# A change to a kernel

A Trainium2 kernel in raw Bass. Each change is traced through the code before it is run; then its result is given, and at the end why.

## The inputs

From the reference program:

~~~python
kernel_name = 'mk_macaron_d1_jaxref_r8_2dfe1f'
_drawn_inputs = setup_inputs
def setup_inputs(seed: int=0):
    np.random.seed(seed)
    _w = jnp.asarray
    def _L0_attn_setup():
        import jax, jax.numpy as jnp
        import numpy as np
        HEADS = 16
        DIM_HEAD = 64
        SEG = 64
        THETA = 10000.0
        NEG_INF = -1e+30
        def _rotate_half(t):
            t2 = t.reshape(*t.shape[:-1], t.shape[-1] // 2, 2)
            return jnp.stack((-t2[..., 1], t2[..., 0]), axis=-1).reshape(t.shape)
        key = jax.random.key(seed)
        ks = jax.random.split(key, 4)
        b, n, d = (2, 512, 128)
        dim_inner = HEADS * DIM_HEAD
        seq = jax.random.normal(ks[0], (b, n, d), dtype=jnp.float32)
        g_norm = jnp.ones((d,), dtype=jnp.float32)
        W_qkv = jax.random.normal(ks[1], (d, 3 * dim_inner), dtype=jnp.float32) * d ** (-0.5)
        W_out = jax.random.normal(ks[2], (dim_inner, d), dtype=jnp.float32) * dim_inner ** (-0.5)
        pm = jax.random.normal(ks[3], (2, HEADS, 16, DIM_HEAD), dtype=jnp.float32) * 0.02
        return {'seq': seq, 'g_norm': g_norm, 'W_qkv': W_qkv, 'W_out': W_out, 'pm': pm}
    _L0_attn_in = _L0_attn_setup()
    def _L0_ffn_setup():
        import jax, jax.numpy as jnp
        import numpy as np
        D_MODEL = 128
        N_EXPERTS = 8
        TOP_K = 2
        HIDDEN = 4 * D_MODEL
        key = jax.random.key(seed)
        ks = jax.random.split(key, 6)
        B, S = (2, 256)
        x = jax.random.normal(ks[0], (B, S, D_MODEL), dtype=jnp.float32)
        shared_w1 = jax.random.normal(ks[1], (HIDDEN, D_MODEL), dtype=jnp.float32) * 0.02
        shared_w2 = jax.random.normal(ks[2], (D_MODEL, HIDDEN), dtype=jnp.float32) * 0.02
        experts_w1 = jax.random.normal(ks[3], (N_EXPERTS, HIDDEN, D_MODEL), dtype=jnp.float32) * 0.02
        experts_w2 = jax.random.normal(ks[4], (N_EXPERTS, D_MODEL, HIDDEN), dtype=jnp.float32) * 0.02
        gate_w = jax.random.normal(ks[5], (N_EXPERTS, D_MODEL), dtype=jnp.float32) * 0.02
        return {'x': x, 'shared_w1': shared_w1, 'shared_w2': shared_w2, 'experts_w1': experts_w1, 'experts_w2': experts_w2, 'gate_w': gate_w}
    _L0_ffn_in = _L0_ffn_setup()
    _d = {'L0_attn_seq': _L0_attn_in['seq'], 'L0_attn_g_norm': _L0_attn_in['g_norm'], 'L0_attn_W_qkv': _L0_attn_in['W_qkv'], 'L0_attn_W_out': _L0_attn_in['W_out'], 'L0_attn_pm': _L0_attn_in['pm'], 'L0_ffn_shared_w1': _L0_ffn_in['shared_w1'], 'L0_ffn_shared_w2': _L0_ffn_in['shared_w2'], 'L0_ffn_experts_w1': _L0_ffn_in['experts_w1'], 'L0_ffn_experts_w2': _L0_ffn_in['experts_w2'], 'L0_ffn_gate_w': _L0_ffn_in['gate_w']}
    _x0 = _d['L0_attn_seq']
    _d['L0_attn_seq'] = jax.random.normal(jax.random.fold_in(jax.random.key(seed), 1), (8, 256, 128), dtype=_x0.dtype)
    del _x0
    return _d
def setup_inputs(seed=0):
    import zlib
    import numpy as np
    out = dict(_drawn_inputs(seed))
    spreads = {'L0_attn_g_norm': (1.0, 0.2)}
    factors = {'L0_attn_pm': 31.897}
    for name, (base, spread) in spreads.items():
        noise = np.random.default_rng([zlib.crc32(name.encode()), seed]).standard_normal(out[name].shape)
        drawn = base * np.exp(spread * noise) if base else spread * noise
        out[name] = jnp.asarray(drawn.astype(out[name].dtype))
    for name, factor in factors.items():
        out[name] = (out[name] * factor).astype(out[name].dtype)
    return out
~~~

## The kernel

This version passes the check below. Parts that the changes do not touch are left out, as marked.

~~~python
from contextlib import ExitStack
import concourse.bass as bass
from concourse import mybir
F32 = mybir.dt.float32
F32R = mybir.dt.float32r
BF16 = mybir.dt.bfloat16
ALU = mybir.AluOpType
ACT = mybir.ActivationFunctionType
AX_X = mybir.AxisListType.X
P = 128
N = 512
NT = N // P
HEADS, DH, SEG, PM = 16, 64, 64, 16
HP = HEADS // 2
PAIRS = HP * NT
KEYS = P + PM
OWN = (0, P + 2 * PM)
PERSISTENT = slice(P, P + 2 * PM)
EXPERTS = 8
FE = 1 + EXPERTS
FJ = 4
FC = FE * FJ
LN_EPS = 1e-5
RMS_EPS = 2.0 ** -23
MASKED = -1e30
QK_COLS = 3 * DH
Q_AT = 2 * FE
K_AT = Q_AT + HP * QK_COLS // N
V_AT = K_AT + HP * QK_COLS // N
OUT_AT = V_AT + 2
BLOCKS = OUT_AT + 2
STAGES = 8
LAG = 3
SR = 4
HR = 3
PR = 3
LEAD = 6
UNITS = 4 * HP
T_LAG, AV_LAG = 2, 3
O_LAG = NT - 1 + AV_LAG
W_LAG = O_LAG + 2
SLOTS = NT * (HP - 1) + W_LAG + 1
PREP = {"stats": 0, "rstd": 1, "rms": 2, "rms_rstd": 3, "x_hat": 5, "transpose": 9, "split": 9,
        "logits": 13, "copy": 13, "compare": 14, "ties": 15, "rank": 16, "chosen": 17, "centre": 18,
        "tanh": 19, "gates": 20, "gates_t": 24, "gates_split": 24}
FINISH = {"transpose": 0, "add": 0}
def macaron(nc, x_in, weights, gate_w, g_norm, pm_k, pm_v, rotary, x_out):
    groups = x_in.shape[0] - 1
    ctx = ExitStack()
    with ctx:
        def sb(name, shape, dt=F32):
            return ctx.enter_context(nc.sbuf_tensor(name, shape, dt))
        def sem(name):
            return ctx.enter_context(nc.semaphore(name))
        w_hi = sb("w_hi", [P, BLOCKS * N], F32R)
        w_lo = sb("w_lo", [P, BLOCKS * N], F32R)
        values = sb("values", [P, NT, HEADS * DH])
        k_diag = [sb(f"k_diag{i}", [P, NT, 2 * KEYS]) for i in range(2)]
        hidden = sb("hidden", [P, SR, N])
        h_hi = sb("h_hi", [P, HR, N], F32R)
        h_lo = sb("h_lo", [P, HR, N], F32R)
        scratch = sb("scratch", [P, 4 * N])
        gate_cols = [scratch[:, i * N:(i + 1) * N] for i in range(2)]
        gated = [scratch[:, (2 + i) * N:(3 + i) * N] for i in range(2)]
# ... lines 65 to 70 left out
        norm_hi = [sb(f"norm_hi{i}", [P, N], F32R) for i in range(3)]
        norm_lo = [sb(f"norm_lo{i}", [P, N], F32R) for i in range(3)]
        gates_t = [sb(f"gates_t{i}", [DH, N], F32R) for i in range(2)]
        x1 = sb("x1", [P, NT, P])
        x2 = sb("x2", [P, NT, P])
        x3 = sb("x3", [P, NT, P])
        x_hat = sb("x_hat", [P, NT, P])
        acc = sb("acc", [P, N])
# ... lines 79 to 86 left out
        pick = sb("pick", [DH, EXPERTS], F32R)
# ... lines 88 to 96 left out
        minus_half = sb("minus_half", [P, NT])
# ... lines 98 to 109 left out
        warm = sb("warm", [P, 1])
        bank = [ctx.enter_context(nc.psum_tensor(f"bank{i}", [P, N], F32)) for i in range(8)]
# ... lines 112 to 114 left out
        split_hi, split_lo = sem("split_hi"), sem("split_lo")
        consts_pool, consts_act, consts_dve, pool_self = sem("consts_pool"), sem("consts_act"), sem("consts_dve"), sem("pool_self")
        hid_made, hid_silu, hid_hi_act, hid_hi_pool, hid_lo = (
            sem("hid_made"), sem("hid_silu"), sem("hid_hi_act"), sem("hid_hi_pool"), sem("hid_lo"))
        down_done, y_used, gcols_made, gcols_copied, acc_added = (
            sem("down_done"), sem("y_used"), sem("gcols_made"), sem("gcols_copied"), sem("acc_added"))
        side_made, side_used = sem("side_made"), sem("side_used")
# ... lines 122 to 126 left out
        v_made, v_copied, proj_made, rot_mul, q_ready, k_ready, k_added, rstd_self = (
            sem("v_made"), sem("v_copied"), sem("proj_made"), sem("rot_mul"), sem("q_ready"), sem("k_ready"),
            sem("k_added"), sem("rstd_self"))
# ... lines 130 to 134 left out
        o_hi, o_lo, wout_done, yatt_copied = sem("o_hi"), sem("o_lo"), sem("wout_done"), sem("yatt_copied")
        def w1(part, e, j):
            return part[:, 2 * e * N + j * P:2 * e * N + (j + 1) * P]
        def w2(part, e, j):
            return part[:, (2 * e + 1) * N + j * P:(2 * e + 1) * N + (j + 1) * P]
        def wait(eng, s, value):
            if not isinstance(value, int) or value > 0:
                eng.wait_ge(s, value)
        def wait_apart(eng, *waits):
            for s, v in waits:
                wait(eng, s, v)
            eng.sem_inc(passed, 1)
        def program(eng, ffn, attention, prep, finish, start):
            start()
            prep(None, role=0, n=0, r=0, m=0, src=x1, loads=1)
            ffn(None, f=0, role=0, m=0, first=True)
            finish(None, role=0, m=3, count=0, g=0)
            prep(None, role=1, n=1, r=0, m=4, src=x2)
            def beside_first_attention(slot):
                prep(slot - 4, role=0, n=2, r=1, m=5, src=x1, loads=2)
            attention(a=0, m=4, beside=beside_first_attention)
            with eng.Fori(0, groups - 1) as g:
                def beside_first_ffn(slot):
                    finish(slot - 4, role=1, m=10 * g + 8, count=g, g=g)
                    prep(slot - 6, role=2, n=3 * g + 3, r=2 * g + 2, m=10 * g + 9, src=x3)
                ffn(beside_first_ffn, f=2 * g + 1, role=0, m=10 * g + 5, first=False)
                def beside_second_ffn(slot):
                    finish(slot - 5, role=0, m=10 * g + 12, count=2 * g + 1, g=g)
                    prep(slot - 6, role=1, n=3 * g + 4, r=g + 1, m=10 * g + 13, src=x2)
                    prep(slot - 11, role=0, n=3 * g + 5, r=2 * g + 3, m=10 * g + 14, src=x1, loads=g + 3)
                ffn(beside_second_ffn, f=2 * g + 2, role=2, m=10 * g + 9, first=False)
                def beside_attention(slot):
                    finish(slot - 3, role=2, m=10 * g + 17, count=2 * g + 2, g=g)
                attention(a=g + 1, m=10 * g + 13, beside=beside_attention)
            g = groups - 1
            finish(None, role=1, m=10 * g + 8, count=g, g=g)
            prep(None, role=2, n=3 * g + 3, r=2 * g + 2, m=10 * g + 9, src=x3)
            ffn(None, f=2 * g + 1, role=2, m=10 * g + 9, first=False)
            finish(None, role=2, m=10 * g + 12, count=2 * g + 1, g=g)
        def steps_of(slot, schedule):
            return [step for step, at in schedule.items() if slot is None or at == slot]
# ... lines 176 to 200 left out
        def _(pe):
            def split3(out, lhs_hi, lhs_lo, rhs_hi, rhs_lo, start, stop):
                nc.tensor.matmul(out, lhs_hi, rhs_hi, start=start, stop=False)
                nc.tensor.matmul(out, lhs_hi, rhs_lo, start=False, stop=False)
                return nc.tensor.matmul(out, lhs_lo, rhs_hi, start=False, stop=stop)
            def start():
                pe.wait_ge(consts_pool, 1)
                pe.wait_ge(consts_dve, 1)
            def ffn(beside, f, role, m, first):
                for c in range(FC + LAG):
                    if c < FC:
                        e, j = divmod(c, FJ)
                        if c == 0:
                            pe.wait_ge(side_used, m + 1)
                        if first and j == 0:
                            pe.wait_ge(split_lo, blocks_before(e + 1))
                        if j == 0 and e >= 1:
                            if e == 1:
                                pe.wait_ge(side_used, m + 3)
                            wait(pe, gcols_copied, EXPERTS * f + e - 1)
                            nc.tensor.matmul(bank[6][:], pick[:, e - 1:e].broadcast_to([DH, P]),
                                             gates_t[role // 2][:], start=True, stop=True).then_inc(gcols_made, 1)
                        wait(pe, hid_silu, FC * f + c - 3)
                        split3(bank[c % 4][:], w1(w_hi, e, j), w1(w_lo, e, j), norm_hi[role][:],
                               norm_lo[role][:], True, True).then_inc(hid_made, 1)
                    if c >= LAG:
                        d = c - LAG
                        e, j = divmod(d, FJ)
                        if j == 0:
                            wait(pe, y_used, FE * f + max(e - 1, 0))
                        pe.wait_ge(hid_lo, FC * f + d + 1)
                        split3(bank[4 + e % 2][:], w2(w_hi, e, j), w2(w_lo, e, j), h_hi[:, d % HR, :],
                               h_lo[:, d % HR, :], j == 0, j == FJ - 1).then_inc(down_done, 1)
                    if beside:
                        beside(c)
            def attention(a, m, beside):
                xh, xl = norm_hi[1], norm_lo[1]
                pe.wait_ge(side_used, m + 1)
                if isinstance(a, int):
                    pe.wait_ge(split_lo, BLOCKS)
                for v in range(2 * NT):
                    t, half = divmod(v, 2)
                    if v >= 2:
                        pe.wait_ge(v_copied, 2 * NT * a + v - 1)
                    cols = slice((V_AT + half) * N, (V_AT + half + 1) * N)
                    rows = slice(t * P, (t + 1) * P)
                    split3(bank[v % 2][:], xh[:, rows], xl[:, rows], w_hi[:, cols], w_lo[:, cols],
                           True, True).then_inc(v_made, 1)
                def project(w):
                    hp, j = divmod(w, 4)
                    if w < 2:
                        pe.wait_ge(v_copied, 2 * NT * a + 2 * NT)
# ... lines 253 to 268 left out
                def transpose(s):
                    pe.wait_ge(p_ready, PAIRS * a + s + 1)
                    if s >= 1:
                        pe.wait_ge(t_copied, PAIRS * a + s)
                    for h in range(2):
                        nc.tensor.transpose(bank[4][:, h * P:(h + 1) * P], probs[s % PR][:, OWN[h]:OWN[h] + P], ident[:])
                    nc.tensor.transpose(bank[4][0:6 * PM, 2 * P:3 * P], pm_parts[:, s % 2, :].bitcast(F32),
                                        ident[:]).then_inc(t_made, 1)
# ... lines 277 to 297 left out
                for s in range(SLOTS):
# ... lines 299 to 303 left out
                        transpose(s - T_LAG)
                    if 0 <= s - AV_LAG < PAIRS:
                        weigh_values(s - AV_LAG)
                    if s >= W_LAG and (s - W_LAG) % NT == 0:
                        times_w_out((s - W_LAG) // NT)
                    beside(s)
            def prep(slot, role, n, r, m, src, loads=None):
                for step in steps_of(slot, PREP):
                    if step == "transpose":
                        pe.wait_ge(xhat_ready, n + 1)
                        wait(pe, side_used, m)
                        for t in range(NT):
                            last = nc.tensor.transpose(side[:, t * P:(t + 1) * P], x_hat[:, t, :], ident[:])
                        last.then_inc(side_made, 1)
                    if step == "logits" and role != 1:
                        pe.wait_ge(side_used, m + 1)
                        for t in range(NT):
                            rows = slice(t * P, (t + 1) * P)
                            last = split3(side[:, t * EXPERTS:(t + 1) * EXPERTS], norm_hi[role][:, rows],
                                          norm_lo[role][:, rows], gate_hi[:], gate_lo[:], True, True)
                        last.then_inc(side_made, 1)
                    if step == "gates_t" and role != 1:
                        pe.wait_ge(gates_ready, r + 1)
                        pe.wait_ge(side_used, m + 2)
                        for t in range(NT):
                            last = nc.tensor.transpose(side[0:EXPERTS, t * P:(t + 1) * P], gates[:, t, :], ident[:])
                        last.then_inc(side_made, 1)
            def finish(slot, role, m, count, g):
                for step in steps_of(slot, FINISH):
                    if step == "transpose":
                        if role == 1:
                            pe.wait_ge(yatt_copied, count + 1)
                        else:
                            pe.wait_ge(acc_added, EXPERTS * (count + 1))
                        pe.wait_ge(side_used, m)
                        for t in range(NT):
                            last = nc.tensor.transpose(side[:, t * P:(t + 1) * P], acc[:, t * P:(t + 1) * P], ident[:])
                        last.then_inc(side_made, 1)
            program(nc.tensor, ffn, attention, prep, finish, start)
        @block.scalar
        def _(act):
            def split_block(b, blk):
                slot = b % (STAGES - 2)
                act.wait_ge(ld_w[slot], 16 * (b // (STAGES - 2) + 1))
                nc.scalar.activation(w_hi[:, blk * N:(blk + 1) * N], stage(values, slot), ACT.Copy).then_inc(split_hi, 1)
            order = split_order()
            def start():
                act.wait_ge(ld_small, 16 * 4)
                nc.scalar.activation(gate_hi[:], gate_raw[:], ACT.Copy)
                act.wait_ge(consts_pool, 2)
                nc.scalar.activation(pick[:], pick_raw[:], ACT.Copy)
                act.wait_ge(ld_pmv, 16)
                nc.scalar.activation(pmv_sb[:], x_hat_stage(values), ACT.Copy).then_inc(consts_act, 1)
                for b in range(blocks_before(1)):
                    split_block(b, order[b])
            def ffn(beside, f, role, m, first):
                for c in range(FC + LAG):
                    if first and c % FJ == 0 and c < FC:
                        e = c // FJ
                        for b in range(blocks_before(e + 1), blocks_before(e + 2)):
                            split_block(b, order[b])
                    if c < FC:
                        act.wait_ge(hid_made, FC * f + c + 1)
                        wait(act, hid_lo, FC * f + c - SR + 1)
                        nc.scalar.activation(hidden[:, c % SR, :], bank[c % 4][:], ACT.Silu).then_inc(hid_silu, 1)
                        if c == FC - 1 and (role == 2 or first):
                            nc.scalar.activation(warm[:], minus_half[:, 0:1], ACT.Exp)
                    d = c - 1
                    if 0 <= d < FC and d % 2 == 1:
                        act.wait_ge(hid_silu, FC * f + d + 1)
                        wait(act, down_done, FC * f + d - HR + 1)
                        nc.scalar.activation(h_hi[:, d % HR, :], hidden[:, d % SR, :], ACT.Copy).then_inc(hid_hi_act, 1)
                    if c % FJ == 0 and 1 <= c // FJ < FE:
                        e = c // FJ
                        act.wait_ge(gcols_made, EXPERTS * f + e)
                        wait(act, y_used, FE * f + e - 1)
                        nc.scalar.activation(gate_cols[e % 2], bank[6][:], ACT.Copy).then_inc(gcols_copied, 1)
                    if beside:
                        beside(c)
            def attention(a, m, beside):
                for v in range(2 * NT):
                    t, half = divmod(v, 2)
                    act.wait_ge(v_made, 2 * NT * a + v + 1)
                    nc.scalar.activation(values[:, t, half * N:(half + 1) * N], bank[v % 2][:],
                                         ACT.Copy).then_inc(v_copied, 1)
                def exps(s):
                    act.wait_ge(max_ready, PAIRS * a + s + 1)
                    if s >= PR:
                        act.wait_ge(t_made, PAIRS * a + s - PR + 1)
# ... lines 393 to 412 left out
                for s in range(SLOTS):
# ... lines 414 to 420 left out
                        copy_transposed(s - T_LAG)
                    if s >= O_LAG and (s - O_LAG) % NT == 0 and (s - O_LAG) // NT < HP:
                        copy_output((s - O_LAG) // NT)
                    beside(s)
                act.wait_ge(wout_done, HP * (a + 1))
                nc.scalar.activation(acc[:], bank[6][:], ACT.Copy).then_inc(yatt_copied, 1)
            def prep(slot, role, n, r, m, src, loads=None):
                for step in steps_of(slot, PREP):
                    if step == "split":
                        act.wait_ge(side_made, m + 1)
                        scale = g_col[:, 0:1] if role == 1 else 1.0
                        nc.scalar.activation(norm_hi[role][:], side[:], ACT.Copy, scale=scale).then_inc(norm_hi_ready, 1)
                    if step == "tanh" and role != 1:
                        act.wait_ge(centred_ready, r + 1)
                        nc.scalar.activation(tanhs[:], centred[:], ACT.Tanh).then_inc(tanh_ready, 1)
                    if step == "gates_split" and role != 1:
                        act.wait_ge(side_made, m + 3)
                        nc.scalar.activation(gates_t[role // 2][0:EXPERTS, :], side[0:EXPERTS, :],
                                             ACT.Copy).then_inc(gates_hi_ready, 1)
            def finish(slot, role, m, count, g):
                pass
            program(nc.scalar, ffn, attention, prep, finish, start)
        @block.vector
        def _(dve):
            order = split_order()
            def split_block(b, blk):
                slot = b % (STAGES - 2)
                dve.wait_ge(split_hi, b + 1)
                cols = slice(blk * N, (blk + 1) * N)
                nc.vector.tensor_tensor(w_lo[:, cols], stage(values, slot), w_hi[:, cols].bitcast(F32),
                                        ALU.subtract).then_inc(split_lo, 1)
            def start():
                dve.wait_ge(consts_act, 1)
                nc.vector.tensor_tensor(gate_lo[:], gate_raw[:], gate_hi[:].bitcast(F32), ALU.subtract)
                low = slice(64, 96)
                nc.vector.tensor_tensor(pmv_sb[low], x_hat_stage(values)[low], pmv_sb[low].bitcast(F32),
                                        ALU.subtract).then_inc(consts_dve, 1)
                dve.wait_ge(consts_pool, 3)
            def ffn(beside, f, role, m, first):
                if first:
                    for b in range(blocks_before(1)):
                        split_block(b, order[b])
                def use_output(e):
                    dve.wait_ge(down_done, FC * f + FJ * (e + 1))
                    y = bank[4 + e % 2][:]
                    if e == 0:
                        nc.vector.tensor_scalar(acc[:], y, 0.5, None, ALU.mult).then_inc(y_used, 1)
                    else:
                        dve.wait_ge(gcols_copied, EXPERTS * f + e)
                        if e >= 3:
                            dve.wait_ge(acc_added, EXPERTS * f + e - 2)
                        nc.vector.tensor_tensor(gated[e % 2], y, gate_cols[e % 2], ALU.mult).then_inc(y_used, 1)
                for c in range(FC + LAG):
                    if first and c % FJ == 0 and c < FC:
                        e = c // FJ
                        for b in range(blocks_before(e + 1), blocks_before(e + 2)):
                            split_block(b, order[b])
                    if c < FC:
                        dve.wait_ge(hid_silu, FC * f + c + 1)
                        if c % 2:
                            dve.wait_ge(hid_hi_act, FC // 2 * f + c // 2 + 1)
                        else:
                            dve.wait_ge(hid_hi_pool, FC // 2 * f + c // 2 + 1)
                        wait(dve, down_done, FC * f + c - HR + 1)
                        nc.vector.tensor_tensor(h_lo[:, c % HR, :], hidden[:, c % SR, :],
                                                h_hi[:, c % HR, :].bitcast(F32), ALU.subtract).then_inc(hid_lo, 1)
                    if c >= FJ - 1 + LAG and (c - LAG) % FJ == FJ - 1:
                        use_output((c - LAG) // FJ)
                    if beside:
                        beside(c)
            def attention(a, m, beside):
                def rotate(w):
                    hp, j = divmod(w, 4)
                    dve.wait_ge(proj_made, UNITS * a + w + 1)
                    if j == 0:
                        wait(dve, q_ready, HP * a + hp)
                    if j == 2:
                        wait(dve, k_ready, HP * a + hp)
                    table = tables[:, j:j + 1, :].broadcast_to([P, 2, N // 2])
                    nc.vector.tensor_tensor(hidden[:, j, :].rearrange("p (b n) -> p b n", b=2),
                                            bank[w % 2][:].rearrange("p (b n) -> p b n", b=2), table,
                                            ALU.mult).then_inc(rot_mul, 1)
# ... lines 503 to 523 left out
                def persistent_lo(s):
                    raw, parts = persistent_parts(s)
                    dve.wait_ge(parts_hi, PAIRS * a + s + 1)
                    nc.vector.tensor_tensor(parts[:, 1, :], raw, parts[:, 0, :].bitcast(F32), ALU.subtract).then_inc(p_ready, 1)
                def output_low(hp):
                    dve.wait_ge(o_hi, HP * a + hp + 1)
                    nc.vector.tensor_tensor(h_lo[:, hp % 2, :], acc[:], h_hi[:, hp % 2, :].bitcast(F32),
                                            ALU.subtract).then_inc(o_lo, 1)
                for w in range(LEAD):
                    rotate(w)
                for s in range(SLOTS):
                    if s < PAIRS:
# ... lines 536 to 549 left out
            LINKS = 5
# ... lines 551 to 619 left out
            def finish(slot, role, m, count, g):
                for step in steps_of(slot, FINISH):
                    if step == "add":
                        dve.wait_ge(side_made, m + 1)
                        old, new = ((x1, x2), (x2, x3), (x3, x3))[role]
                        if role == 1:
                            wait(dve, st_out, 16 * g + 16)
                        nc.vector.tensor_tensor(new[:], side[:].rearrange("p (t d) -> p t d", t=NT), old[:],
                                                ALU.add).then_inc(side_used, 1)
            program(nc.vector, ffn, attention, prep, finish, start)
        @block.gpsimd
        def _(pool):
            def start():
# ... lines 633 to 669 left out
                last.then_inc(consts_pool, 1)
                pool.wait_ge(consts_pool, 3)
                pool.wait_ge(ld_small, 16 * 4)
            def ffn(beside, f, role, m, first):
                def add_output(e):
                    pool.wait_ge(y_used, FE * f + e + 1)
                    if e >= 2:
                        pool.wait_ge(acc_added, EXPERTS * f + e - 1)
                    nc.gpsimd.tensor_tensor(acc[:], acc[:], gated[e % 2], ALU.add).then_inc(acc_added, 1)
                for c in range(FC + LAG + 1):
                    if c < FC and c % 2 == 0:
                        wait_apart(pool, (hid_silu, FC * f + c + 1), (down_done, FC * f + c - HR + 1))
                        nc.gpsimd.tensor_scalar(h_hi[:, c % HR, :], hidden[:, c % SR, :], 1.0, 1.0,
                                                ALU.mult, ALU.mult).then_inc(hid_hi_pool, 1)
                    d = c - LAG - 1
                    if d >= 2 * FJ - 1 and d % FJ == FJ - 1:
                        add_output(d // FJ)
                    if beside and c < FC + LAG:
                        beside(c)
            def attention(a, m, beside):
                def add_products(w):
                    hp, j = divmod(w, 4)
                    if j == 1:
                        pool.wait_ge(rot_mul, UNITS * a + w + 1)
                        if hp >= 2:
                            pool.wait_ge(s_made, PAIRS * a + NT * (hp - 1))
# ... lines 696 to 711 left out
                def output_hi(hp):
                    waits = [(o_raw, HP * a + hp + 1)]
                    if hp >= 2:
                        waits.append((wout_done, HP * a + hp - 1))
                    wait_apart(pool, *waits)
                    nc.gpsimd.tensor_scalar(h_hi[:, hp % 2, :], acc[:], 1.0, 1.0, ALU.mult, ALU.mult).then_inc(o_hi, 1)
                for w in range(LEAD):
                    add_products(w)
                for s in range(SLOTS):
                    if s + LEAD < UNITS:
# ... lines 722 to 725 left out
            LINKS = 5
            def prep(slot, role, n, r, m, src, loads=None):
                for step in steps_of(slot, PREP):
# ... lines 729 to 745 left out
                    if step == "rms_rstd" and role == 1:
                        link(nc.gpsimd.tensor_tensor(rstd[:, 3, :], rstd[:, 2, :], minus_half[:], ALU.pow), 5)
                        nc.gpsimd.tensor_tensor(rstd[:, 3, :], rstd[:, 3, :], rstd[:, 1, :], ALU.mult).then_inc(rstd_ready, 1)
            def finish(slot, role, m, count, g):
                pass
            program(nc.gpsimd, ffn, attention, prep, finish, start)
def stage(values, slot):
    return values[:, slot // 2, slot % 2 * N:(slot % 2 + 1) * N]
def x_hat_stage(values):
    return values[0:96, NT - 1, :].rearrange("p (h d) -> p h d", h=HP)
def blocks_before(experts):
    rest = BLOCKS - Q_AT
    experts = min(experts, FE)
    return 2 * experts + (rest * (experts - 1) + FE - 2) // (FE - 1)
# ... lines 760 to 766 left out
def kernel(L0_attn_seq, L0_attn_g_norm, L0_attn_W_qkv, L0_attn_W_out, L0_attn_pm,
# ... lines 768 to 784 left out
    w1 = np.concatenate([np.asarray(L0_ffn_shared_w1)[None], np.asarray(L0_ffn_experts_w1)])
    w2 = np.concatenate([np.asarray(L0_ffn_shared_w2)[None], np.asarray(L0_ffn_experts_w2)])
    w1 = w1.transpose(2, 0, 1)
    w2 = w2.reshape(FE, d, FJ, P).transpose(3, 0, 2, 1).reshape(P, FE, FJ * d)
# ... lines 789 to 806 left out
    for name, a in ins.items():
        arrays[name] = np.ascontiguousarray(a)
        args.append(nc.dram_tensor(name, a.shape, mb.dt.from_np(a.dtype), kind="ExternalInput").ap())
    args.append(nc.dram_tensor("out", shape, mb.dt.float32, kind="ExternalOutput").ap())
# ... lines 811 to 815 left out
~~~

## The check

Each version is built for the chip and then run in the instruction-level simulator with its race detector on. The run must end, and the outputs must be finite and agree with the reference within bounds. A version can fail by a data race, a semaphore race, a deadlock, NaN or inf, wrong values, a read of memory that it has not written, or a refusal by the build. The simulator fills memory that was never written with NaN and refuses most reads of bytes that still belong to an earlier tile.

## Change 1, to the kernel above

~~~diff
--- before.py
+++ after.py
@@ -36,6 +36,8 @@
 PR = 3
 LEAD = 6
 UNITS = 4 * HP
+TAIL = LAG + 1
+HEAD = 4
 T_LAG, AV_LAG = 2, 3
 O_LAG = NT - 1 + AV_LAG
 W_LAG = O_LAG + 2
@@ -137,6 +139,9 @@
             return part[:, 2 * e * N + j * P:2 * e * N + (j + 1) * P]
         def w2(part, e, j):
             return part[:, (2 * e + 1) * N + j * P:(2 * e + 1) * N + (j + 1) * P]
+        def y_bank(e, f, role):
+            odd = f % 2 if isinstance(f, int) else 1 - role // 2
+            return bank[4 + (e + odd) % 2][:]
         def wait(eng, s, value):
             if not isinstance(value, int) or value > 0:
                 eng.wait_ge(s, value)
@@ -144,32 +149,37 @@
             for s, v in waits:
                 wait(eng, s, v)
             eng.sem_inc(passed, 1)
-        def program(eng, ffn, attention, prep, finish, start):
+        def program(eng, ffn_slot, ffn, attention, prep, finish, start):
             start()
             prep(None, role=0, n=0, r=0, m=0, src=x1, loads=1)
-            ffn(None, f=0, role=0, m=0, first=True)
+            ffn(None, f=0, role=0, m=0, before=None, splits=True)
+            for c in range(FC, FC + TAIL):
+                ffn_slot(c, f=0, role=0)
             finish(None, role=0, m=3, count=0, g=0)
             prep(None, role=1, n=1, r=0, m=4, src=x2)
             def beside_first_attention(slot):
-                prep(slot - 4, role=0, n=2, r=1, m=5, src=x1, loads=2)
-            attention(a=0, m=4, beside=beside_first_attention)
+                prep(slot - 3, role=0, n=2, r=1, m=5, src=x1, loads=2)
+            attention(a=0, m=4, beside=beside_first_attention, before=None, then=dict(f=1, role=0, m=5))
             with eng.Fori(0, groups - 1) as g:
                 def beside_first_ffn(slot):
                     finish(slot - 4, role=1, m=10 * g + 8, count=g, g=g)
-                    prep(slot - 6, role=2, n=3 * g + 3, r=2 * g + 2, m=10 * g + 9, src=x3)
-                ffn(beside_first_ffn, f=2 * g + 1, role=0, m=10 * g + 5, first=False)
+                    prep(slot - 5, role=2, n=3 * g + 3, r=2 * g + 2, m=10 * g + 9, src=x3)
+                ffn(beside_first_ffn, f=2 * g + 1, role=0, m=10 * g + 5, before="attention", attentions=g + 1)
                 def beside_second_ffn(slot):
                     finish(slot - 5, role=0, m=10 * g + 12, count=2 * g + 1, g=g)
                     prep(slot - 6, role=1, n=3 * g + 4, r=g + 1, m=10 * g + 13, src=x2)
                     prep(slot - 11, role=0, n=3 * g + 5, r=2 * g + 3, m=10 * g + 14, src=x1, loads=g + 3)
-                ffn(beside_second_ffn, f=2 * g + 2, role=2, m=10 * g + 9, first=False)
+                ffn(beside_second_ffn, f=2 * g + 2, role=2, m=10 * g + 9, before=dict(f=2 * g + 1, role=0))
                 def beside_attention(slot):
-                    finish(slot - 3, role=2, m=10 * g + 17, count=2 * g + 2, g=g)
-                attention(a=g + 1, m=10 * g + 13, beside=beside_attention)
+                    finish(slot - 4, role=2, m=10 * g + 17, count=2 * g + 2, g=g)
+                attention(a=g + 1, m=10 * g + 13, beside=beside_attention, before=dict(f=2 * g + 2, role=2),
+                          then=dict(f=2 * g + 3, role=0, m=10 * g + 14))
             g = groups - 1
             finish(None, role=1, m=10 * g + 8, count=g, g=g)
             prep(None, role=2, n=3 * g + 3, r=2 * g + 2, m=10 * g + 9, src=x3)
-            ffn(None, f=2 * g + 1, role=2, m=10 * g + 9, first=False)
+            ffn(None, f=2 * g + 1, role=2, m=10 * g + 9, before=None, unused=HEAD)
+            for c in range(FC, FC + TAIL):
+                ffn_slot(c, f=2 * g + 1, role=2, unused=HEAD)
             finish(None, role=2, m=10 * g + 12, count=2 * g + 1, g=g)
         def steps_of(slot, schedule):
             return [step for step, at in schedule.items() if slot is None or at == slot]
@@ -206,46 +216,60 @@
             def start():
                 pe.wait_ge(consts_pool, 1)
                 pe.wait_ge(consts_dve, 1)
-            def ffn(beside, f, role, m, first):
-                for c in range(FC + LAG):
-                    if c < FC:
-                        e, j = divmod(c, FJ)
-                        if c == 0:
-                            pe.wait_ge(side_used, m + 1)
-                        if first and j == 0:
-                            pe.wait_ge(split_lo, blocks_before(e + 1))
-                        if j == 0 and e >= 1:
-                            if e == 1:
-                                pe.wait_ge(side_used, m + 3)
-                            wait(pe, gcols_copied, EXPERTS * f + e - 1)
-                            nc.tensor.matmul(bank[6][:], pick[:, e - 1:e].broadcast_to([DH, P]),
-                                             gates_t[role // 2][:], start=True, stop=True).then_inc(gcols_made, 1)
-                        wait(pe, hid_silu, FC * f + c - 3)
-                        split3(bank[c % 4][:], w1(w_hi, e, j), w1(w_lo, e, j), norm_hi[role][:],
-                               norm_lo[role][:], True, True).then_inc(hid_made, 1)
-                    if c >= LAG:
-                        d = c - LAG
-                        e, j = divmod(d, FJ)
-                        if j == 0:
-                            wait(pe, y_used, FE * f + max(e - 1, 0))
-                        pe.wait_ge(hid_lo, FC * f + d + 1)
-                        split3(bank[4 + e % 2][:], w2(w_hi, e, j), w2(w_lo, e, j), h_hi[:, d % HR, :],
-                               h_lo[:, d % HR, :], j == 0, j == FJ - 1).then_inc(down_done, 1)
+            def first_product(c, f, role, m, unused=0):
+                if c == 0:
+                    pe.wait_ge(side_used, m + 1)
+                e, j = divmod(c, FJ)
+                wait(pe, hid_silu, FC * f + unused + c - 3)
+                split3(bank[c % 4][:], w1(w_hi, e, j), w1(w_lo, e, j), norm_hi[role][:],
+                       norm_lo[role][:], True, True).then_inc(hid_made, 1)
+            def spread_gates(e, f, role, m, attentions):
+                if e == 1:
+                    pe.wait_ge(side_used, m + 3)
+                    if attentions is not None:
+                        pe.wait_ge(yatt_copied, attentions)
+                wait(pe, gcols_copied, EXPERTS * f + e - 1)
+                nc.tensor.matmul(bank[6][:], pick[:, e - 1:e].broadcast_to([DH, P]),
+                                 gates_t[role // 2][:], start=True, stop=True).then_inc(gcols_made, 1)
+            def ffn_slot(c, f, role, m=None, begun=0, attentions=None, unused=0, splits=False):
+                if splits and c < FC and c % FJ == 0:
+                    pe.wait_ge(split_lo, blocks_before(c // FJ + 1))
+                if FJ <= c < FC and c % FJ == 0:
+                    spread_gates(c // FJ, f, role, m, attentions)
+                if begun <= c < FC:
+                    first_product(c, f, role, m, unused)
+                if LAG <= c < FC + LAG:
+                    d = c - LAG
+                    e, j = divmod(d, FJ)
+                    if j == 0:
+                        wait(pe, y_used, FE * f + e - 1)
+                    pe.wait_ge(hid_lo, FC * f + d + 1)
+                    split3(y_bank(e, f, role), w2(w_hi, e, j), w2(w_lo, e, j), h_hi[:, d % HR, :],
+                           h_lo[:, d % HR, :], j == 0, j == FJ - 1).then_inc(down_done, 1)
+            def ffn(beside, f, role, m, before, attentions=None, unused=0, splits=False):
+                for c in range(FC):
+                    ffn_slot(c, f, role, m, HEAD if before == "attention" else 0, attentions, unused, splits)
+                    if isinstance(before, dict) and c < TAIL:
+                        ffn_slot(FC + c, **before)
                     if beside:
                         beside(c)
-            def attention(a, m, beside):
+            def attention(a, m, beside, before, then):
                 xh, xl = norm_hi[1], norm_lo[1]
                 pe.wait_ge(side_used, m + 1)
                 if isinstance(a, int):
                     pe.wait_ge(split_lo, BLOCKS)
                 for v in range(2 * NT):
                     t, half = divmod(v, 2)
+                    if before and v == 0:
+                        pe.wait_ge(hid_silu, FC * (before["f"] + 1))
                     if v >= 2:
                         pe.wait_ge(v_copied, 2 * NT * a + v - 1)
                     cols = slice((V_AT + half) * N, (V_AT + half + 1) * N)
                     rows = slice(t * P, (t + 1) * P)
                     split3(bank[v % 2][:], xh[:, rows], xl[:, rows], w_hi[:, cols], w_lo[:, cols],
                            True, True).then_inc(v_made, 1)
+                    if before and v < TAIL:
+                        ffn_slot(FC + v, **before)
                 def project(w):
                     hp, j = divmod(w, 4)
                     if w < 2:
@@ -304,6 +328,8 @@
                         transpose(s - T_LAG)
                     if 0 <= s - AV_LAG < PAIRS:
                         weigh_values(s - AV_LAG)
+                    if 0 <= s - SLOTS + HEAD < HEAD:
+                        first_product(s - SLOTS + HEAD, **then)
                     if s >= W_LAG and (s - W_LAG) % NT == 0:
                         times_w_out((s - W_LAG) // NT)
                     beside(s)
@@ -339,7 +365,7 @@
                         for t in range(NT):
                             last = nc.tensor.transpose(side[:, t * P:(t + 1) * P], acc[:, t * P:(t + 1) * P], ident[:])
                         last.then_inc(side_made, 1)
-            program(nc.tensor, ffn, attention, prep, finish, start)
+            program(nc.tensor, ffn_slot, ffn, attention, prep, finish, start)
         @block.scalar
         def _(act):
             def split_block(b, blk):
@@ -356,32 +382,39 @@
                 nc.scalar.activation(pmv_sb[:], x_hat_stage(values), ACT.Copy).then_inc(consts_act, 1)
                 for b in range(blocks_before(1)):
                     split_block(b, order[b])
-            def ffn(beside, f, role, m, first):
-                for c in range(FC + LAG):
-                    if first and c % FJ == 0 and c < FC:
-                        e = c // FJ
-                        for b in range(blocks_before(e + 1), blocks_before(e + 2)):
+            def silu(c, f, role, unused=0):
+                act.wait_ge(hid_made, FC * f + unused + c + 1)
+                wait(act, hid_lo, FC * f + c - SR + 1)
+                nc.scalar.activation(hidden[:, c % SR, :], bank[c % 4][:], ACT.Silu).then_inc(hid_silu, 1)
+            def ffn_slot(c, f, role, begun=0, unused=0):
+                if begun <= c < FC:
+                    silu(c, f, role, unused)
+                d = c - 1
+                if 0 <= d < FC and d % 2 == 1:
+                    act.wait_ge(hid_silu, FC * f + unused + d + 1)
+                    wait(act, down_done, FC * f + d - HR + 1)
+                    nc.scalar.activation(h_hi[:, d % HR, :], hidden[:, d % SR, :], ACT.Copy).then_inc(hid_hi_act, 1)
+                if FJ <= c < FC and c % FJ == 0:
+                    e = c // FJ
+                    act.wait_ge(gcols_made, EXPERTS * f + e)
+                    wait(act, y_used, FE * f + e - 1)
+                    nc.scalar.activation(gate_cols[e % 2], bank[6][:], ACT.Copy).then_inc(gcols_copied, 1)
+            def ffn(beside, f, role, m, before, attentions=None, unused=0, splits=False):
+                for c in range(FC):
+                    if splits and c % FJ == 0:
+                        for b in range(blocks_before(c // FJ + 1), blocks_before(c // FJ + 2)):
                             split_block(b, order[b])
-                    if c < FC:
-                        act.wait_ge(hid_made, FC * f + c + 1)
-                        wait(act, hid_lo, FC * f + c - SR + 1)
-                        nc.scalar.activation(hidden[:, c % SR, :], bank[c % 4][:], ACT.Silu).then_inc(hid_silu, 1)
-                        if c == FC - 1 and (role == 2 or first):
-                            nc.scalar.activation(warm[:], minus_half[:, 0:1], ACT.Exp)
-                    d = c - 1
-                    if 0 <= d < FC and d % 2 == 1:
-                        act.wait_ge(hid_silu, FC * f + d + 1)
-                        wait(act, down_done, FC * f + d - HR + 1)
-                        nc.scalar.activation(h_hi[:, d % HR, :], hidden[:, d % SR, :], ACT.Copy).then_inc(hid_hi_act, 1)
-                    if c % FJ == 0 and 1 <= c // FJ < FE:
-                        e = c // FJ
-                        act.wait_ge(gcols_made, EXPERTS * f + e)
-                        wait(act, y_used, FE * f + e - 1)
-                        nc.scalar.activation(gate_cols[e % 2], bank[6][:], ACT.Copy).then_inc(gcols_copied, 1)
+                    ffn_slot(c, f, role, HEAD if before == "attention" else 0, unused)
+                    if isinstance(before, dict) and c < TAIL:
+                        ffn_slot(FC + c, **before)
                     if beside:
                         beside(c)
-            def attention(a, m, beside):
+                if role == 2 or splits:
+                    nc.scalar.activation(warm[:], minus_half[:, 0:1], ACT.Exp)
+            def attention(a, m, beside, before, then):
                 for v in range(2 * NT):
+                    if before and v < TAIL:
+                        ffn_slot(FC + v, **before)
                     t, half = divmod(v, 2)
                     act.wait_ge(v_made, 2 * NT * a + v + 1)
                     nc.scalar.activation(values[:, t, half * N:(half + 1) * N], bank[v % 2][:],
@@ -421,6 +454,10 @@
                         copy_transposed(s - T_LAG)
                     if s >= O_LAG and (s - O_LAG) % NT == 0 and (s - O_LAG) // NT < HP:
                         copy_output((s - O_LAG) // NT)
+                    if 0 <= s - SLOTS + HEAD < HEAD:
+                        if s - SLOTS + HEAD == 0:
+                            act.wait_ge(k_ready, HP * (a + 1))
+                        silu(s - SLOTS + HEAD, then["f"], then["role"])
                     beside(s)
                 act.wait_ge(wout_done, HP * (a + 1))
                 nc.scalar.activation(acc[:], bank[6][:], ACT.Copy).then_inc(yatt_copied, 1)
@@ -439,7 +476,7 @@
                                              ACT.Copy).then_inc(gates_hi_ready, 1)
             def finish(slot, role, m, count, g):
                 pass
-            program(nc.scalar, ffn, attention, prep, finish, start)
+            program(nc.scalar, ffn_slot, ffn, attention, prep, finish, start)
         @block.vector
         def _(dve):
             order = split_order()
@@ -456,39 +493,42 @@
                 nc.vector.tensor_tensor(pmv_sb[low], x_hat_stage(values)[low], pmv_sb[low].bitcast(F32),
                                         ALU.subtract).then_inc(consts_dve, 1)
                 dve.wait_ge(consts_pool, 3)
-            def ffn(beside, f, role, m, first):
-                if first:
+            def use_output(e, f, role):
+                dve.wait_ge(down_done, FC * f + FJ * (e + 1))
+                y = y_bank(e, f, role)
+                if e == 0:
+                    nc.vector.tensor_scalar(acc[:], y, 0.5, None, ALU.mult).then_inc(y_used, 1)
+                else:
+                    dve.wait_ge(gcols_copied, EXPERTS * f + e)
+                    if e >= 3:
+                        dve.wait_ge(acc_added, EXPERTS * f + e - 2)
+                    nc.vector.tensor_tensor(gated[e % 2], y, gate_cols[e % 2], ALU.mult).then_inc(y_used, 1)
+            def ffn_slot(c, f, role, unused=0):
+                if c < FC:
+                    dve.wait_ge(hid_silu, FC * f + unused + c + 1)
+                    if c % 2:
+                        dve.wait_ge(hid_hi_act, FC // 2 * f + c // 2 + 1)
+                    else:
+                        dve.wait_ge(hid_hi_pool, FC // 2 * f + c // 2 + 1)
+                    wait(dve, down_done, FC * f + c - HR + 1)
+                    nc.vector.tensor_tensor(h_lo[:, c % HR, :], hidden[:, c % SR, :],
+                                            h_hi[:, c % HR, :].bitcast(F32), ALU.subtract).then_inc(hid_lo, 1)
+                if FJ - 1 + LAG <= c < FC + LAG and (c - LAG) % FJ == FJ - 1:
+                    use_output((c - LAG) // FJ, f, role)
+            def ffn(beside, f, role, m, before, attentions=None, unused=0, splits=False):
+                if splits:
                     for b in range(blocks_before(1)):
                         split_block(b, order[b])
-                def use_output(e):
-                    dve.wait_ge(down_done, FC * f + FJ * (e + 1))
-                    y = bank[4 + e % 2][:]
-                    if e == 0:
-                        nc.vector.tensor_scalar(acc[:], y, 0.5, None, ALU.mult).then_inc(y_used, 1)
-                    else:
-                        dve.wait_ge(gcols_copied, EXPERTS * f + e)
-                        if e >= 3:
-                            dve.wait_ge(acc_added, EXPERTS * f + e - 2)
-                        nc.vector.tensor_tensor(gated[e % 2], y, gate_cols[e % 2], ALU.mult).then_inc(y_used, 1)
-                for c in range(FC + LAG):
-                    if first and c % FJ == 0 and c < FC:
-                        e = c // FJ
-                        for b in range(blocks_before(e + 1), blocks_before(e + 2)):
+                for c in range(FC):
+                    if splits and c % FJ == 0:
+                        for b in range(blocks_before(c // FJ + 1), blocks_before(c // FJ + 2)):
                             split_block(b, order[b])
-                    if c < FC:
-                        dve.wait_ge(hid_silu, FC * f + c + 1)
-                        if c % 2:
-                            dve.wait_ge(hid_hi_act, FC // 2 * f + c // 2 + 1)
-                        else:
-                            dve.wait_ge(hid_hi_pool, FC // 2 * f + c // 2 + 1)
-                        wait(dve, down_done, FC * f + c - HR + 1)
-                        nc.vector.tensor_tensor(h_lo[:, c % HR, :], hidden[:, c % SR, :],
-                                                h_hi[:, c % HR, :].bitcast(F32), ALU.subtract).then_inc(hid_lo, 1)
-                    if c >= FJ - 1 + LAG and (c - LAG) % FJ == FJ - 1:
-                        use_output((c - LAG) // FJ)
+                    ffn_slot(c, f, role, unused)
+                    if isinstance(before, dict) and c < TAIL:
+                        ffn_slot(FC + c, **before)
                     if beside:
                         beside(c)
-            def attention(a, m, beside):
+            def attention(a, m, beside, before, then):
                 def rotate(w):
                     hp, j = divmod(w, 4)
                     dve.wait_ge(proj_made, UNITS * a + w + 1)
@@ -529,6 +569,9 @@
                     dve.wait_ge(o_hi, HP * a + hp + 1)
                     nc.vector.tensor_tensor(h_lo[:, hp % 2, :], acc[:], h_hi[:, hp % 2, :].bitcast(F32),
                                             ALU.subtract).then_inc(o_lo, 1)
+                if before:
+                    for c in range(FC, FC + TAIL):
+                        ffn_slot(c, **before)
                 for w in range(LEAD):
                     rotate(w)
                 for s in range(SLOTS):
@@ -626,7 +669,7 @@
                             wait(dve, st_out, 16 * g + 16)
                         nc.vector.tensor_tensor(new[:], side[:].rearrange("p (t d) -> p t d", t=NT), old[:],
                                                 ALU.add).then_inc(side_used, 1)
-            program(nc.vector, ffn, attention, prep, finish, start)
+            program(nc.vector, ffn_slot, ffn, attention, prep, finish, start)
         @block.gpsimd
         def _(pool):
             def start():
@@ -670,23 +713,27 @@
                 last.then_inc(consts_pool, 1)
                 pool.wait_ge(consts_pool, 3)
                 pool.wait_ge(ld_small, 16 * 4)
-            def ffn(beside, f, role, m, first):
-                def add_output(e):
-                    pool.wait_ge(y_used, FE * f + e + 1)
-                    if e >= 2:
-                        pool.wait_ge(acc_added, EXPERTS * f + e - 1)
-                    nc.gpsimd.tensor_tensor(acc[:], acc[:], gated[e % 2], ALU.add).then_inc(acc_added, 1)
-                for c in range(FC + LAG + 1):
-                    if c < FC and c % 2 == 0:
-                        wait_apart(pool, (hid_silu, FC * f + c + 1), (down_done, FC * f + c - HR + 1))
-                        nc.gpsimd.tensor_scalar(h_hi[:, c % HR, :], hidden[:, c % SR, :], 1.0, 1.0,
-                                                ALU.mult, ALU.mult).then_inc(hid_hi_pool, 1)
-                    d = c - LAG - 1
-                    if d >= 2 * FJ - 1 and d % FJ == FJ - 1:
-                        add_output(d // FJ)
-                    if beside and c < FC + LAG:
+            def add_output(e, f):
+                pool.wait_ge(y_used, FE * f + e + 1)
+                if e >= 2:
+                    pool.wait_ge(acc_added, EXPERTS * f + e - 1)
+                nc.gpsimd.tensor_tensor(acc[:], acc[:], gated[e % 2], ALU.add).then_inc(acc_added, 1)
+            def ffn_slot(c, f, role, unused=0):
+                if c < FC and c % 2 == 0:
+                    wait_apart(pool, (hid_silu, FC * f + unused + c + 1), (down_done, FC * f + c - HR + 1))
+                    nc.gpsimd.tensor_scalar(h_hi[:, c % HR, :], hidden[:, c % SR, :], 1.0, 1.0,
+                                            ALU.mult, ALU.mult).then_inc(hid_hi_pool, 1)
+                d = c - LAG - 1
+                if d >= 2 * FJ - 1 and d % FJ == FJ - 1:
+                    add_output(d // FJ, f)
+            def ffn(beside, f, role, m, before, attentions=None, unused=0, splits=False):
+                for c in range(FC):
+                    ffn_slot(c, f, role, unused)
+                    if isinstance(before, dict) and c < TAIL:
+                        ffn_slot(FC + c, **before)
+                    if beside:
                         beside(c)
-            def attention(a, m, beside):
+            def attention(a, m, beside, before, then):
                 def add_products(w):
                     hp, j = divmod(w, 4)
                     if j == 1:
@@ -715,6 +762,9 @@
                         waits.append((wout_done, HP * a + hp - 1))
                     wait_apart(pool, *waits)
                     nc.gpsimd.tensor_scalar(h_hi[:, hp % 2, :], acc[:], 1.0, 1.0, ALU.mult, ALU.mult).then_inc(o_hi, 1)
+                if before:
+                    for c in range(FC, FC + TAIL):
+                        ffn_slot(c, **before)
                 for w in range(LEAD):
                     add_products(w)
                 for s in range(SLOTS):
@@ -748,7 +798,7 @@
                         nc.gpsimd.tensor_tensor(rstd[:, 3, :], rstd[:, 3, :], rstd[:, 1, :], ALU.mult).then_inc(rstd_ready, 1)
             def finish(slot, role, m, count, g):
                 pass
-            program(nc.gpsimd, ffn, attention, prep, finish, start)
+            program(nc.gpsimd, ffn_slot, ffn, attention, prep, finish, start)
 def stage(values, slot):
     return values[:, slot // 2, slot % 2 * N:(slot % 2 + 1) * N]
 def x_hat_stage(values):
~~~

### Trace

**Step 1. Inventory, in diff order.**
- Constants TAIL=4 and HEAD=4. `y_bank` picks bank 4 or 5 by the parity of e+f.
- `program`: in the loop, each FFN's slots 36..39 move into the next FFN or attention (`before`). Four first products of the next FFN move into the end of attention (`then`). Preps move to slot-3 and slot-5, a finish moves to slot-4, and the last FFN gets `unused=HEAD`.
- PE: `first_product`, `spread_gates`, `ffn_slot`, attention tail and head; banks 0..6, `hid_silu`, `y_used`, `yatt_copied`.
- ACT: `silu`, `ffn_slot`, the head behind `k_ready`; `hidden`, `h_hi`.
- DVE and Pool: tails before `rotate` and `add_products`; `h_lo`, `gated`, `acc`.

**Step 2. Names and arguments.** Every engine's `ffn_slot` accepts f, role and unused. `**before` carries f and role. `**then` carries f, role and m, which `first_product` accepts. The positional calls on PE (m, begun, attentions, unused, splits) and ACT (begun, unused) match their signatures. Sound.

**Step 3. Does y_bank agree on both sides?** Inside the loop, role 0 has f=2g+1 and odd=1; role 2 has f=2g+2 and odd=0. The last FFN has integer f=2g+1 with role 2, and `f % 2` gives 1. PE and DVE use the same function. Expert 8 of f sits in bank 4+f%2, and expert 0 of f+1 in the other bank. Expert 7 shared that other bank, and `wait(pe, y_used, FE * f + e - 1)` at e=0 requires outputs through the old e=7. Closed by that wait.

**Step 4. FFN into FFN, can it lock?** PE order is new 0, old d=33, new 1, old 34, new 2, old 35, new 3 with new d=0.
DVE at old c=35 needs `hid_hi_act` for 35. ACT issues that at slot 36, after new silu(0). Silu(0) needs new product 0, whose waits are `hid_silu` FC*f-3 and the already made `side_used`. Its own `hid_lo` wait is FC*f-3, old index 32, done. ACT's copy of 35 needs `down_done` through d=32, issued in old slot 35. No cycle.
New h_hi[0] waits for `down_done` FC*f-2, which includes old d=33, the last reader of h_hi[0]. ACT's new d=1 waits for FC*f-1, old 34. DVE reaches old `use_output(8)` after new c=2; PE's old 35 follows new 2, which needs only old silus. Pool's old `add_output(8)` follows at c=3. The chain ends.

**Step 5. Is acc overwritten early?** Finish role 0 transposes acc on PE at slot 5, after `acc_added` for all eight adds. New `use_output(0)` writes acc after d=3, issued by PE at c=6. The Trainium skill's tensor page states that MATMULs complete in program order, so `down_done` of d=3 follows the transposes. For gated[1], new e=1 comes on DVE after the finish add, hence after old `add_output(7)`. gate_cols[1] at c=4 waits for `y_used` FE*f. Closed.

**Step 6. FFN into attention.** Product v=0 into bank 0 waits for `hid_silu` FC*(f+1), so every Silu has read its bank. ACT performs slot 36 before copying v=0; that needs only d=32. PE then issues old 33, 34, 35 after v=0, 1, 2; v=2 needs one `v_copied`. DVE's tail waits for old d=35, and Pool's for `y_used`. Both finish before `rotate` and `add_products`, so hidden's old readers are done before rotation writes it.
Old e=8 is in bank 4; `transpose(0)` writes bank 4 only after `p_ready`, which DVE increments later than its tail. Finish at slot 4 reads acc on PE before values for hp=0 are complete at slot 6; ACT's `copy_output(0)` at s=6 comes later. Its wait is in a left-out body.

**Step 7. Attention into FFN: banks.** O_LAG=6, W_LAG=8, SLOTS=37, so heads are at s=33..36. At s=33 PE first does `transpose(31)` under `p_ready` PAIRS*(a+1). Rotations that read banks 0 and 1 precede that DVE increment. The bank assignment and readers of `scores` are left out; the probabilities for pair 31 are complete by that wait. The product also waits for `side_used` m+1: loop prep role 0 splits at 9+11=20, first-attention prep at 12, both early enough.
Expert 0 of odd f now uses bank 5. Its d=0 is behind `times_w_out(7)`, whose body is left out, but `yatt_copied` and the output chain lie before the ACT copy of d=1; d=0 itself follows `times_w_out(7)` in PE order, whose operands come from the copied output through `o_hi` and `o_lo`.

**Step 8. Does the early Silu overwrite rotation data?** ACT waits for `k_ready` HP*(a+1). `rotate` uses that same count before reusing hidden[2], so the K reads are over. The Q add of hp=7 must precede the scores that PE issued before product 0; ACT's `hid_made` wait follows those. hidden slots 0..3 are free.

**Step 9. Does the early hid_silu release h_hi too soon?** Previously ACT passed `wout_done` before silu(0); now it does not.
h_hi[0] is last read by `times_w_out(6)` at s=32, ahead of `first_product(0)` at s=33, whose `hid_made` feeds Silu and then Pool's wait. h_hi[1] is read by `times_w_out(7)` at s=36. Its FFN writer is ACT's d=1 at slot 2, after `act.wait_ge(wout_done, HP * (a + 1))`.
h_lo[0] follows `hid_hi_pool`, h_lo[1] follows `hid_hi_act`. The suspicion does not hold.

**Step 10. Head order and locks.** ACT at s=34 runs `copy_output(7)` before silu(1); PE at s=34 weighs pair 31 before product 1. Product 3 at s=36 waits for `hid_silu` FC*f, already met, then `times_w_out(7)` runs and ACT reaches its final wait. FFN slots with begun=4 skip products and Silus but retain down products and copies; c=4 waits for counts FC*f+1.
Bank 6 is guarded by `pe.wait_ge(yatt_copied, attentions)` with g+1, matching attentions 0..g.

**Step 11. Last FFN.** The final loop attention leaves four products and Silus for the same f. All `hid_made` and `hid_silu` waits add 4. Product 0 waits for FC*f+1, so the discarded silu(0) has read bank 0. `hid_lo` and `down_done` have no extra counts and no offset. `yatt_copied` is covered by the preceding finish on PE.

**Step 12. Shortened beside range.** Slots now end at 35; the latest prep step is 24+11=35, so none is lost. PE transposes gates there and ACT splits them before its slot 36, needing earlier DVE work only. Prep role 2 starts at slot 5, after the slot-4 addition to x3.

**Step 13. Weighing.** No cycle, early overwrite or count error emerged. The riskiest access is the FFN's new write of h_hi[1] near `times_w_out(7)`; ACT's `wout_done` wait closes it. Left-out attention bodies keep a residual risk in banks 2 and 3 and in shared scratch. The forecast is a pass.

Verdict before the run: it passes the check (chance of passing: 83 in 100).

### Result

The version passed the check.

## Why change 1 passed

A near version failed with a data race:

~~~text
PsumBankConflict: PSUM bank conflict (core 0): DVE READ(bank4) and the earlier PE WRITE(bank4) both use PSUM bank 4, partitions 0-31, and nothing orders them: the earlier instruction is PE instruction #911 and engine DVE is only synchronized with PE instructions through #905.
Prior Instruction I-1615 :  PE Matmult out=[dt.float32@bank4_set:[[512, 128], [1, 512]]] in=[dt.float32r@h_hi_set:[[1536, 128], [1, 512]], dt.float32r@w_lo_set+512:[[14336, 128], [1, 128]]] start_tensor_calc=False stop_tensor_calc=False tile_size=(128, 128) tile_position=(0, 0)  update:S[down_done]++1
[cut]
~~~

From that version to this one:

~~~diff
--- before.py
+++ after.py
@@ -140,6 +140,7 @@
         def w2(part, e, j):
             return part[:, (2 * e + 1) * N + j * P:(2 * e + 1) * N + (j + 1) * P]
-        def y_bank(role, e, unused):
-            return bank[4 + e % 2][:]
+        def y_bank(e, f, role):
+            odd = f % 2 if isinstance(f, int) else 1 - role // 2
+            return bank[4 + (e + odd) % 2][:]
         def wait(eng, s, value):
             if not isinstance(value, int) or value > 0:
@@ -244,5 +245,5 @@
                         wait(pe, y_used, FE * f + e - 1)
                     pe.wait_ge(hid_lo, FC * f + d + 1)
-                    split3(y_bank(role, e, unused), w2(w_hi, e, j), w2(w_lo, e, j), h_hi[:, d % HR, :],
+                    split3(y_bank(e, f, role), w2(w_hi, e, j), w2(w_lo, e, j), h_hi[:, d % HR, :],
                            h_lo[:, d % HR, :], j == 0, j == FJ - 1).then_inc(down_done, 1)
             def ffn(beside, f, role, m, before, attentions=None, unused=0, splits=False):
@@ -493,7 +494,7 @@
                                         ALU.subtract).then_inc(consts_dve, 1)
                 dve.wait_ge(consts_pool, 3)
-            def use_output(e, f, role, unused):
+            def use_output(e, f, role):
                 dve.wait_ge(down_done, FC * f + FJ * (e + 1))
-                y = y_bank(role, e, unused)
+                y = y_bank(e, f, role)
                 if e == 0:
                     nc.vector.tensor_scalar(acc[:], y, 0.5, None, ALU.mult).then_inc(y_used, 1)
@@ -514,5 +515,5 @@
                                             h_hi[:, c % HR, :].bitcast(F32), ALU.subtract).then_inc(hid_lo, 1)
                 if FJ - 1 + LAG <= c < FC + LAG and (c - LAG) % FJ == FJ - 1:
-                    use_output((c - LAG) // FJ, f, role, unused)
+                    use_output((c - LAG) // FJ, f, role)
             def ffn(beside, f, role, m, before, attentions=None, unused=0, splits=False):
                 if splits:
~~~

The riskiest place is where one FFN runs into the next. In the base kernel, `wait(pe, y_used, FE * f + max(e - 1, 0))` made expert 0 wait for all FE*f earlier outputs. The new `wait(pe, y_used, FE * f + e - 1)` asks at e=0 for FE*f-1, so the previous expert 8 may still be unread. PE issues the new d=0 at slot 3, after old d=35. Its `hid_lo` wait is met by DVE at new c=0, before DVE's old `use_output(8)`, which follows new c=2.

The line that keeps this right is `return bank[4 + (e + odd) % 2][:]`. Expert 0 takes the bank of old expert 7, whose read that count covers. Expert 1 returns to old expert 8's bank and waits for FE*f, which includes its read.

The near version's `bank[4 + e % 2]` puts expert 8 and the next expert 0 both in bank 4. Its message names a PE write from `w_lo_set+512`, that is w2 with e=0, j=0, with `h_hi` at d=0, incrementing `down_done`. The DVE read is not named further, but the only DVE reads of bank 4 in the printed code are those of `use_output`, and the reads of the same FFN wait for a `down_done` count past d=0, so it is the previous FFN's `use_output(8)`. The numbers fit: six matmuls, three for new product 3 and three for new d=0, lead from old d=35's last one, #905, to #911. The rule is in the code's counts and the message; the Trainium skill's PSUM page likewise bars PE and VectorE from one bank and quadrant at once.

On a chip. No chip run of this version is shown, and a pass in the simulator leaves that open.

The trace in hindsight. The forecast was right. Step 3 decided it: recounted, expert 8 of f has bank 4+f%2, the next expert 0 has the other, and FE*(f+1)-1 equals FE*f+8, all outputs through e=7. Step 4's order also holds: new d=0 comes at c=3, and old `use_output(8)` follows new c=2. Step 13 ranked h_hi[1] as riskiest, while the near run broke at step 3's bank choice. Steps 6, 7 and 8 rested partly on the left-out `copy_output`, `times_w_out` and `scores`. The pass settles their doubts for the simulator only.

To carry over. When two phases that alternate accumulator banks are overlapped and the entry wait is loosened by one, check whether the last tile of one phase and the first of the next share a bank, and which read the new count covers.
